# Two-block buffering of the attention weight tiles between VectorE and TensorE, with both engines' block loops regrouped in pairs and the DMA scratch resized

A Trainium2 kernel in raw Bass, reviewed for correctness before it was run.

## The reference

~~~python
import numpy as np
import jax
import jax.numpy as jnp
def _softmax(x, axis=-1):
    return jax.nn.softmax(x, axis=axis)
def _gelu(x):
    return jax.nn.gelu(x, approximate=True)
def _silu(x):
    return jax.nn.silu(x)
def _sigmoid(x):
    return jax.nn.sigmoid(x)
def _layernorm(x, axis=-1, eps=1e-05):
    m = jnp.mean(x, axis=axis, keepdims=True)
    v = jnp.var(x, axis=axis, keepdims=True)
    return (x - m) / jnp.sqrt(v + eps)
def _scatter_add(tgt, idx, src, axis=0):
    return tgt.at[idx].add(src)
def _segment_sum(src, seg, n):
    return jax.ops.segment_sum(src, seg, n)
kernel_name = 'mk_adj_preln_d2_adj_r2_9d97a6'
def setup_inputs(seed: int=0):
    np.random.seed(seed)
    _w = jnp.asarray
    def _rec_inputs():
        import jax
        import jax.numpy as jnp
        _gk = jax.random.key(seed)
        x = -0.0002928 + 1 * jax.random.normal(jax.random.fold_in(_gk, 1), (8192, 128), jnp.float32)
        _a = jax.random.bernoulli(jax.random.fold_in(_gk, 2), 0.00195312, (8192, 8192))
        _a = jnp.logical_or(_a, jnp.swapaxes(_a, -1, -2))
        _a = jnp.logical_or(_a, jnp.eye(8192, dtype=bool))
        adj = _a.astype(jnp.int32)
        return (x, adj)
    x, adj = _rec_inputs()
    def _L0_gnn_setup():
        import jax, jax.numpy as jnp
        import numpy as np
        N = 8192
        D = 128
        key = jax.random.key(seed)
        k1, k2, k3, k4 = jax.random.split(key, 4)
        x = jax.random.normal(k1, (N, D), dtype=jnp.float32)
        adj = jax.random.randint(k2, (N, N), 0, 2, dtype=jnp.int32)
        W = jax.random.normal(k3, (D, D), dtype=jnp.float32) * 0.05
        b = jax.random.normal(k4, (D,), dtype=jnp.float32) * 0.05
        return {'x': x, 'adj': adj, 'W': W, 'b': b}
    _L0_gnn_all = _L0_gnn_setup()
    _L0_gnn_in = {k: v for k, v in _L0_gnn_all.items() if k in ('W', 'b')}
    del _L0_gnn_all
    def _L1_gnn_setup():
        import jax, jax.numpy as jnp
        import numpy as np
        N = 4096
        F_IN = 128
        F_OUT = 128
        ALPHA = 0.2
        NEG_BIG = -9000000000000000.0
        key = jax.random.key(seed)
        k1, k2, k3, k4 = jax.random.split(key, 4)
        h = jax.random.normal(k1, (N, F_IN), dtype=jnp.float32)
        adj = jax.random.randint(k2, (N, N), 0, 2, dtype=jnp.int32)
        W = jax.random.normal(k3, (F_IN, F_OUT), dtype=jnp.float32) * (1.414 / np.sqrt(F_IN))
        a = jax.random.normal(k4, (2 * F_OUT, 1), dtype=jnp.float32) * (1.414 / np.sqrt(2 * F_OUT))
        return {'h': h, 'adj': adj, 'W': W, 'a': a}
    _L1_gnn_all = _L1_gnn_setup()
    _L1_gnn_in = {k: v for k, v in _L1_gnn_all.items() if k in ('W', 'a')}
    del _L1_gnn_all
    return {'x': x, 'adj': adj, 'L0_gnn_W': _L0_gnn_in['W'], 'L0_gnn_b': _L0_gnn_in['b'], 'L1_gnn_W': _L1_gnn_in['W'], 'L1_gnn_a': _L1_gnn_in['a']}
def reference(x, adj, L0_gnn_W, L0_gnn_b, L1_gnn_W, L1_gnn_a):
    import jax
    import jax.numpy as jnp
    def _L0_gnn_ref(x, adj, W, b):
        import jax, jax.numpy as jnp
        import numpy as np
        N = 8192
        D = 128
        a = (adj == 1).astype(x.dtype)
        deg = jnp.sum(a, axis=1, keepdims=True)
        agg = jnp.einsum('ij,jf->if', a, x) / deg
        return agg @ W.T + b
    def _L1_gnn_ref(h, adj, W, a):
        import jax, jax.numpy as jnp
        import numpy as np
        N = 4096
        F_IN = 128
        F_OUT = 128
        ALPHA = 0.2
        NEG_BIG = -9000000000000000.0
        wh = h @ W
        wh1 = wh @ a[:F_OUT, :]
        wh2 = wh @ a[F_OUT:, :]
        e = wh1 + wh2.T
        e = jnp.where(e > 0, e, ALPHA * e)
        e = jnp.where(adj > 0, e, NEG_BIG)
        attention = jax.nn.softmax(e, axis=-1)
        h_prime = attention @ wh
        return jax.nn.elu(h_prime)
    h = jnp.maximum(_layernorm(x, axis=-1), 0.0)
    x = x + _L0_gnn_ref(h, adj, L0_gnn_W, L0_gnn_b)
    h = jnp.maximum(_layernorm(x, axis=-1), 0.0)
    x = x + _L1_gnn_ref(h, adj, L1_gnn_W, L1_gnn_a)
    return x
_drawn_inputs = setup_inputs
def setup_inputs(seed=0):
    import zlib
    import numpy as np
    out = dict(_drawn_inputs(seed))
    spreads = {}
    factors = {}
    for name, (base, spread) in spreads.items():
        noise = np.random.default_rng([zlib.crc32(name.encode()), seed]).standard_normal(out[name].shape)
        drawn = base * np.exp(spread * noise) if base else spread * noise
        out[name] = jnp.asarray(drawn.astype(out[name].dtype))
    for name, factor in factors.items():
        out[name] = (out[name] * factor).astype(out[name].dtype)
    return out
~~~

## The kernel before

This version passed the check below.

Parts that the change does not touch are left out, as marked.

~~~python
from contextlib import ExitStack
import concourse.bass as bass
from concourse import mybir
P = 128
LEAK = 0.2
LN_EPS = 1e-5
LIFT = 36.0
H_SCALE = 2048.0
GATE = 64.0
ALU = mybir.AluOpType
ACT = mybir.ActivationFunctionType
F32 = mybir.dt.float32
F16 = mybir.dt.float16
BF16 = mybir.dt.bfloat16
U8 = mybir.dt.uint8
I32 = mybir.dt.int32
def two_layer_gnn(nc, x, adj, w0t, b0, w1, a, out):
    D = x.shape[2]
    BLOCKS = adj.shape[0]
    CHUNKS = adj.shape[1]
    TJ = adj.shape[3]
    BLK = adj.shape[4]
    JT = CHUNKS * TJ
    QUARTERS = 4
    QC = CHUNKS // QUARTERS
    ADJ_RING = 6
    EQ_RING = 2 * QC
    GT_RING = 2 * QC
    SEG = 4
    UP_SEG = 8
    STATISTICS_AT = {(0, 1): 2, (0, 3): 3}
    NORMALIZE_AT = {(0, 0): 1, (1, 0): 2, (2, 0): 3}
    HIGH_AT = {(0, 0): 1, (1, 0): 2, (2, 0): 3}
    LOW_AT = {(0, 2): 1, (1, 1): 2, (2, 1): 3}
    HW = 2 * D + 1
    YW = D + 1
    NQ = BLOCKS * QUARTERS
    assert TJ * P == BLK and BLOCKS * TJ == JT and QC == 4 and BLOCKS == CHUNKS
    strips, segments, segment_at = [], [], {}
    def add_segment(lo, hi, when):
        if hi > lo:
            segment_at.setdefault(when, []).append(len(segments))
            segments.append((len(strips), lo, hi))
    for s in range(BLOCKS - 1):
        for q in range(QUARTERS):
            add_segment((s + 1) * q // QUARTERS, (s + 1) * (q + 1) // QUARTERS, (s + 2, q))
        strips.append((s, 0, s + 1))
    upper = [BLOCKS - 1]
    while len(upper) < BLOCKS:
        n = len(upper)
        upper.append((n - 1) // 2 if n % 2 else BLOCKS - 1 - n // 2)
    assert sorted(upper) == list(range(BLOCKS))
    for n, s in enumerate(upper):
        first = s + 1 if n else 0
        for lo in range(first, BLOCKS, UP_SEG):
            add_segment(lo, min(lo + UP_SEG, BLOCKS), ("upper", n))
        strips.append((s, first, BLOCKS))
    LOWER = BLOCKS - 1
    UPPER_SEGMENTS = [z for z, (m, _, _) in enumerate(segments) if m >= LOWER]
    def unpacked_upto(z):
        return z + 1 + max(0, z + 1 - UPPER_SEGMENTS[0])
    strip_last_segment = {m: z for z, (m, _, _) in enumerate(segments)}
    units_before, n = [], 0
    for _, lo, hi in segments:
        units_before.append(n)
        n += TJ * (hi - lo)
    units_upto_strip = {m: units_before[z] + TJ * (segments[z][2] - segments[z][1])
                        for m, z in strip_last_segment.items()}
    def row_slot(m):
        return (m if m < LOWER else m - LOWER + 1) % 2
    def times_loaded(n):
        return (n + 1) // 2
    gt_dram = nc.dram_tensor("gt_bits", [BLOCKS, P, CHUNKS // 2, BLK], U8, kind="Internal").ap()
    r_dram = nc.dram_tensor("r_rows", [BLOCKS, P, BLK], F32, kind="Internal").ap()
    x1_dram = nc.dram_tensor("x1_rows", [BLOCKS, P, TJ, D], F32, kind="Internal").ap()
    low_dram = nc.dram_tensor("lower_sums", [BLOCKS, P, TJ, YW], F32, kind="Internal").ap()
    ctx = ExitStack()
    with ctx:
        def sb(name, shape, dt):
            return ctx.enter_context(nc.sbuf_tensor(name, shape, dt))
        def ps(name, shape):
            return ctx.enter_context(nc.psum_tensor(name, shape, F32))
        def sem(name):
            return ctx.enter_context(nc.semaphore(name))
        h = sb("h", [P, JT, HW], F16)
        y = sb("y", [P, JT, YW], F32)
        adj_in = sb("adj_in", [P, ADJ_RING, TJ, BLK], I32)
        eq = sb("eq", [P, EQ_RING, TJ, BLK], BF16)
        gt = sb("gt", [P, GT_RING, TJ, BLK], U8)
        bits_out = sb("bits_out", [P, 2, QC // 2, BLK], U8)
        bits_in = sb("bits_in", [P, 2, SEG // 2 + 1, BLK], U8)
        strip_mask = sb("strip_mask", [P, SEG, TJ, BLK], U8)
        prob = sb("prob", [P, TJ, BLK], F32)
        r_row = sb("r_row", [P, 2, BLK], F32)
        strip_sum = sb("strip_sum", [P, 2, TJ, YW], F32)
        low_in = sb("low_in", [P, 2, TJ, YW], F32)
        xb = sb("xb", [P, TJ, D], F32)
        x1 = sb("x1", [P, 2, TJ, D], F32)
        agg_raw = low_in[:].rearrange("p r t f -> p (r t f)")[:, 0:TJ * HW].rearrange("p (t f) -> p t f", t=TJ)
        agg = sb("agg", [P, TJ, D], F32)
        feat_t = sb("feat_t", [P, TJ, P], F32)
        stats = sb("stats", [P, JT, 6], F32)
        mean_var = sb("mean_var", [P, JT, 2], F32)
        rstd = sb("rstd", [P, JT], F32)
        rdeg = sb("rdeg", [P, TJ], F32)
        g_col = sb("g_col", [P, JT], F32)
        v_col = sb("v_col", [P, TJ], F32)
        fin_rec = sb("fin_rec", [P, 2, TJ], F32)
        ident = sb("ident", [P, P], F32)
        w0t_s = sb("w0t_s", [P, D], F32)
        w1_s = sb("w1_s", [P, D], F32)
        b_s = sb("b_s", [P, D], F32)
        a_s = sb("a_s", [P, 2, D], F32)
        wa = sb("wa", [P, 2], F32)
        wa_rep = sb("wa_rep", [P, 2, P], F32)
        ones = sb("ones", [P, P], F32)
        vmax = sb("vmax", [P, 1], F32)
        cst = sb("cst", [P, 6], F32)
        g_bias, f_bias, r_bias = cst[:, 0:1], cst[:, 1:2], cst[:, 2:3]
        gate_bias, eps, scaled_eps = cst[:, 3:4], cst[:, 4:5], cst[:, 5:6]
        adj_flat = adj_in[:].rearrange("p r t f -> p (r t f)").bitcast(U8)
        MASK_BYTES = UP_SEG * TJ * BLK
        up_mask = adj_flat[:, 0:2 * MASK_BYTES].rearrange("p (r b t f) -> p r b t f", r=2, b=UP_SEG, t=TJ)
        up_bits = adj_flat[:, 2 * MASK_BYTES:2 * MASK_BYTES + 2 * (UP_SEG // 2 + 1) * BLK].rearrange(
            "p (r b f) -> p r b f", r=2, b=UP_SEG // 2 + 1)
        def pairs_of(z):
            _, lo, hi = segments[z]
            return lo // 2, (hi + 1) // 2
        def bits_of(z):
            first, end = pairs_of(z)
            return (bits_in if segments[z][0] < LOWER else up_bits)[:, z % 2, 0:end - first, :]
        def mask_of(z):
            m, lo, hi = segments[z]
            return strip_mask[:, 0:hi - lo] if m < LOWER else up_mask[:, z % 2, 0:hi - lo]
        neg = feat_t
        pos = agg
        junk = agg
        bank = 512
        agg_ps = ps("agg_ps", [P, TJ, bank])
        strip_ps = ps("strip_ps", [P, 2, bank])
        turn_ps = ps("turn_ps", [P, bank])
        proj_ps = ps("proj_ps", [P, bank])
        def strip_banks(m):
            return strip_ps[:] if m < LOWER or (m - LOWER) % 2 == 0 else agg_ps[:, 0:2]
        def strip_out(m, i):
            return strip_banks(m)[:, i // 2, (i % 2) * YW:(i % 2 + 1) * YW]
        const_loaded = sem("const_loaded")
        x_loaded = [sem(f"x_loaded{q}") for q in range(QUARTERS)]
        adj_loaded = [sem(f"adj_loaded{r}") for r in range(ADJ_RING)]
        bits_stored = [sem(f"bits_stored{r}") for r in range(2)]
        bits_loaded = [sem(f"bits_loaded{r}") for r in range(2)]
        xblk_loaded = sem("xblk_loaded")
        rows_stored = [sem(f"rows_stored{r}") for r in range(2)]
        sums_stored = [sem(f"sums_stored{r}") for r in range(2)]
# ... lines 155 to 194 left out
        prob_made = sem("prob_made")
        prob_used = sem("prob_used")
        strip_taken = sem("strip_taken")
        rec_made = sem("rec_made")
# ... lines 199 to 203 left out
        def _(sp):
# ... lines 205 to 215 left out
            def load_bits(z):
# ... lines 217 to 222 left out
                if m == LOWER:
                    sp.wait_ge(eq_made, BLOCKS * CHUNKS)
                    sp.wait_ge(gt_made, BLOCKS * CHUNKS)
                first, end = pairs_of(z)
                sp.dma_start(bits_of(z), gt_dram[s, :, first:end, :])\
                  .then_inc(bits_loaded[z % 2], 16)
            def load_x_block(t):
# ... lines 230 to 232 left out
            def store_rows(t):
                sp.wait_ge(x1_made, t + 1)
                sp.dma_start(x1_dram[t], x1[:, t % 2]).then_inc(rows_stored[t % 2], 16)
                sp.wait_ge(r_made, t + 1)
                sp.dma_start(r_dram[t], r_row[:, t % 2, :]).then_inc(rows_stored[t % 2], 16)
            def store_sums(s):
                sp.wait_ge(strip_taken, s + 1)
                sp.dma_start(low_dram[s], strip_sum[:, s % 2]).then_inc(sums_stored[s % 2], 16)
            def load_r(n):
# ... lines 242 to 244 left out
                sp.wait_ge(prob_made, units_upto_strip[m - 2])
                sp.dma_start(r_row[:, row_slot(m), :], r_dram[upper[n]]).then_inc(r_loaded[row_slot(m)], 16)
            def load_rest(n):
                slot = row_slot(LOWER + n)
                if n >= 2:
                    sp.wait_ge(out_made, n - 1)
# ... lines 251 to 260 left out
            for t in range(BLOCKS + 1):
                for q in range(QUARTERS):
                    Q = t * QUARTERS + q
                    for z in segment_at.get(divmod(Q + 1, QUARTERS), []):
                        load_bits(z)
                    for g in range((Q + 1) * QC + ADJ_RING, (Q + 2) * QC + ADJ_RING):
                        if g < BLOCKS * CHUNKS:
                            load_adj(g)
                    if t < BLOCKS:
                        store_bits(Q)
                    if q == 3 and t < BLOCKS:
                        load_x_block(t)
                    if q == 0 and t >= 2:
                        store_rows(t - 2)
                    if q == 1 and t >= 3:
                        store_sums(t - 3)
            for n in range(BLOCKS):
# ... lines 278 to 281 left out
                if n == 0:
                    store_rows(BLOCKS - 1)
                    store_sums(LOWER - 1)
                else:
                    load_rest(n)
                if n >= 2:
# ... lines 288 to 292 left out
        def _(pool):
# ... lines 294 to 320 left out
            for n in range(BLOCKS):
                slot = row_slot(LOWER + n)
                if n == 0:
                    pool.wait_ge(rows_stored[slot], 32 * BLOCKS // 2)
                else:
                    pool.wait_ge(rest_loaded[slot], 32 * times_loaded(n))
                link(nc.gpsimd.tensor_scalar(x1[:, slot], x1[:, slot], -1.0, None, ALU.add))
                pool.wait_ge(exp_made, n + 1)
                link(nc.gpsimd.tensor_tensor(pos[:], pos[:], x1[:, slot], ALU.add))
                nc.gpsimd.tensor_tensor(pos[:], pos[:], neg[:], ALU.add).then_inc(out_made, 1)
        @block.scalar
        def _(act):
# ... lines 333 to 361 left out
            def take_strip(m):
                act.wait_ge(prob_used, units_upto_strip[m])
                if 2 <= m < LOWER + 2:
                    act.wait_ge(sums_stored[m % 2], 16 * (m // 2))
# ... lines 366 to 386 left out
            def take_turn(n):
                t, second = divmod(n, 2)
                act.wait_ge(turn_done, 3 * t + second + 1)
                if second == 0 and t >= 1:
                    act.wait_ge(turn_done, 3 * t)
                if second == 1:
                    act.wait_ge(proj_done, 2 * t + 1)
                nc.scalar.activation(feat_t[:].rearrange("p t f -> p (t f)"), turn_ps[:],
                                     ACT.Relu if second else ACT.Copy).then_inc(turn_taken, 1)
            def take_sums(t):
                act.wait_ge(eq_used, CHUNKS * (t + 1))
# ... lines 398 to 404 left out
            def factors(e):
# ... lines 406 to 412 left out
                if e >= 2:
                    act.wait_ge(rows_stored[e % 2], 32 * (e // 2))
                    act.wait_ge(prob_made, units_upto_strip[e - 2])
                nc.scalar.activation(r_row[:, e % 2, :], turn_ps[:], ACT.Relu, bias=vmax[:, 0:1]).then_inc(u_made, 1)
                act.wait_ge(u_made, e + 1)
                nc.scalar.activation(r_row[:, e % 2, :], r_row[:, e % 2, :], ACT.Exp, bias=r_bias,
                                     scale=LEAK - 1.0).then_inc(r_made, 1)
                act.wait_ge(gf_made, e + 1)
# ... lines 421 to 429 left out
            for t in range(BLOCKS + 1):
                e = t - 1
                for q in range(QUARTERS):
                    Q = t * QUARTERS + q
                    if q == 0 and e >= 0:
                        take_sums(e)
                    if q == 0 and t >= 3:
                        take_strip(t - 3)
                    if q == 1 and e >= 0:
                        take_turn(2 * e)
                    if q == 3 and e >= 0:
                        take_turn(2 * e + 1)
                    for p in range(QC):
                        gate(Q + 1, p)
                        if t == 0 and (q, p) in HIGH_AT:
                            high_half(HIGH_AT[q, p])
                        if t == 0 and (q, p) == (0, 3):
                            ln_std_of(2)
                    if q == 2 and e >= 0:
                        std(e)
                    if q == 3 and e >= 0:
                        factors(e)
                    if q == 3 and t == 0:
                        act.wait_ge(norm_made, 1)
                        nc.scalar.activation(vmax[:], turn_ps[:, 0:1], ACT.Sqrt, scale=float(D))\
# ... lines 455 to 462 left out
        def _(dve):
# ... lines 464 to 489 left out
            def low_half(q):
                n = JT // QUARTERS
                js = slice(q * n, (q + 1) * n)
                dve.wait_ge(ln_made, q + 1)
                dve.wait_ge(ln_high, q + 1)
                nc.vector.scalar_tensor_tensor(out=h[:, js, D:2 * D], in0=y[:, js, 0:D], scalar=0.0,
                                               in1=h[:, js, 0:D], op0=ALU.max, op1=ALU.subtract)\
                    .then_inc(h_made, 1)
            def equal(Q, p):
                g = Q * QC + p
                if Q < NQ:
                    dve.wait_ge(adj_loaded[g % ADJ_RING], 16 * (g // ADJ_RING + 1))
                    if g >= EQ_RING:
                        dve.wait_ge(eq_used, g - EQ_RING + 1)
                    nc.vector.tensor_scalar(eq[:, g % EQ_RING], adj_in[:, g % ADJ_RING], 1.0, None,
                                            ALU.is_equal).then_inc(eq_made, 1)
            def pack(Q):
                dve.wait_ge(gt_made, QC * (Q + 1))
                if Q >= 2:
                    dve.wait_ge(bits_stored[Q % 2], 16 * (Q // 2))
                half = slice((Q % 2) * QC, (Q % 2 + 1) * QC)
                g4 = gt[:, half].rearrange("p c (h k) f -> p (c h) k f", k=2).bitcast(I32)
                nc.vector.scalar_tensor_tensor(out=g4[:, :, 0, :], in0=g4[:, :, 0, :], scalar=1, in1=g4[:, :, 1, :],
                                               op0=ALU.logical_shift_left,
                                               op1=ALU.bitwise_or).then_inc(pairs_made, 1)
                dve.wait_ge(pairs_made, Q + 1)
                g2 = gt[:, half].bitcast(I32)
                nc.vector.scalar_tensor_tensor(out=g2[:, :, 0, :], in0=g2[:, :, 0, :], scalar=2,
                                               in1=g2[:, :, 2, :], op0=ALU.logical_shift_left,
                                               op1=ALU.bitwise_or).then_inc(quads_made, 1)
                dve.wait_ge(quads_made, Q + 1)
                nc.vector.scalar_tensor_tensor(out=bits_out[:, Q % 2].bitcast(I32), in0=g2[:, 0::2, 0, :],
                                               scalar=TJ, in1=g2[:, 1::2, 0, :], op0=ALU.logical_shift_left,
                                               op1=ALU.bitwise_or).then_inc(bits_made, 1)
            def unpack(z):
                m, lo, hi = segments[z]
                s = strips[m][0]
                dve.wait_ge(bits_loaded[z % 2], 16 * (z // 2 + 1))
                reused = z - 1 if m < LOWER else z - 2
                if m >= LOWER and reused < UPPER_SEGMENTS[0]:
                    dve.wait_ge(gt_made, BLOCKS * CHUNKS)
                    dve.wait_ge(eq_made, BLOCKS * CHUNKS)
                elif reused >= 0:
                    dve.wait_ge(prob_made, units_before[reused + 1])
                unpack_tiles(z, range(TJ) if m < LOWER else range(TJ // 2))
            def unpack_tiles(z, tiles):
                _, lo, hi = segments[z]
                first_pair = pairs_of(z)[0]
                for k in tiles:
                    for odd in (0, 1):
                        first = lo + (odd - lo) % 2
                        n = len(range(first, hi, 2))
                        if n:
                            pair = first // 2 - first_pair
                            last = nc.vector.tensor_scalar(
                                mask_of(z)[:, first - lo::2, k, :].bitcast(I32),
                                bits_of(z)[:, pair:pair + n, :].bitcast(I32),
                                TJ * (1 - odd) + TJ - 1 - k, 0x01010101, ALU.logical_shift_right, ALU.bitwise_and)
                last.then_inc(masks_made, 1)
            def unpack_rest(z):
                unpack_tiles(z, range(TJ // 2, TJ))
            def weights(z, b):
                m, lo, hi = segments[z]
                s = strips[m][0]
                if isinstance(b, int) and b == 0:
                    if m <= LOWER:
                        dve.wait_ge(r_made, s + 1)
                    else:
                        dve.wait_ge(r_loaded[row_slot(m)], 16 * times_loaded(m - LOWER))
                    dve.wait_ge(masks_made, unpacked_upto(z))
                for k in range(TJ):
                    if units_before[z] > 0 or (isinstance(b, int) and b > 0):
                        dve.wait_ge(prob_used, b * TJ + (units_before[z] + k - TJ + 1))
                    nc.vector.scalar_tensor_tensor(
                        out=prob[:, k, :], in0=r_row[:, row_slot(m), :],
                        scalar=g_col[:, bass.ds(b * TJ + (lo * TJ + k), 1)],
                        in1=mask_of(z)[:, bass.ds(b, 1), k, :].rearrange("p o f -> p (o f)"),
                        op0=ALU.max, op1=ALU.mult).then_inc(prob_made, 1)
            def residual_norm(e):
                dve.wait_ge(agg_made, e + 1)
                link(nc.vector.reciprocal(rdeg[:], agg_raw[:, :, 2 * D]))
                dve.wait_ge(proj_done, 2 * e + 1)
                dve.wait_ge(xb_made, e + 1)
                if e >= 2:
                    dve.wait_ge(rows_stored[e % 2], 32 * (e // 2))
                for i in range(TJ):
                    last = nc.vector.scalar_tensor_tensor(out=x1[:, e % 2, i, :], in0=proj_ps[:, i * D:(i + 1) * D],
                                                          scalar=rdeg[:, i:i + 1], in1=xb[:, i, :],
                                                          op0=ALU.mult, op1=ALU.add)
                last.then_inc(x1_made, 1)
                dve.wait_ge(x1_made, e + 1)
                for i in range(TJ):
                    last = nc.vector.bn_stats(stats[:, i, :], x1[:, e % 2, i, :])
                link(last)
                for i in range(TJ):
                    last = nc.vector.bn_aggr(mean_var[:, i, :], stats[:, i, :])
                last.then_inc(dev_ready, 1)
            def second_norm(e):
                dve.wait_ge(dev_ready, e + 1)
                dve.wait_ge(std_made, e + 1)
                link(nc.vector.reciprocal(rstd[:, 0:TJ], rstd[:, 0:TJ]))
                for i in range(TJ):
                    last = nc.vector.tensor_scalar(agg[:, i, :], x1[:, e % 2, i, :], mean_var[:, i, 0:1],
                                                   rstd[:, i:i + 1], ALU.subtract, ALU.mult)
                last.then_inc(h1_made, 1)
            def logits(e):
                dve.wait_ge(proj_done, 2 * e + 2)
                if e >= 1:
                    dve.wait_ge(gf_made, e)
                for i in range(TJ):
                    last = nc.vector.tensor_tensor_reduce(junk[:, i, :], proj_ps[:, i * D:(i + 1) * D], a_s[:, 1, :],
                                                          1.0, 0.0, ALU.mult, ALU.add, v_col[:, i:i + 1])
                last.then_inc(v_made, 1)
            def invert(n):
                m = LOWER + n
                dve.wait_ge(strip_taken, m + 1)
                total = strip_sum[:, m % 2]
                if n >= 1:
                    dve.wait_ge(rest_loaded[row_slot(m)], 32 * times_loaded(n))
                    link(nc.vector.tensor_tensor(total, total, low_in[:, row_slot(m)], ALU.add))
                    dve.wait_ge(exp_made, n)
                link(nc.vector.reciprocal(fin_rec[:, 0, :], total[:, :, D]))
                nc.vector.tensor_scalar(fin_rec[:, 1, :], fin_rec[:, 0, :], -1.0, None,
                                        ALU.mult).then_inc(rec_made, 1)
            statistics(0)
            equal(0, 0)
            statistics(1)
            equal(0, 1)
            invert_std(0)
            normalize(0)
            equal(0, 2)
            low_half(0)
            equal(0, 3)
            for t in range(BLOCKS + 1):
                e = t - 1
                for q in range(QUARTERS):
                    Q = t * QUARTERS + q
                    z = segment_at.get((t, q), [None])[0]
                    blocks = 0 if z is None else segments[z][2] - segments[z][1]
                    for p in range(QC):
                        equal(Q + 1, p)
                        if t == 0:
                            if (q, p) in STATISTICS_AT:
                                statistics(STATISTICS_AT[q, p])
                            if (q, p) == (1, 0):
                                invert_std(2)
                            if (q, p) in NORMALIZE_AT:
                                normalize(NORMALIZE_AT[q, p])
                            if (q, p) in LOW_AT:
                                low_half(LOW_AT[q, p])
                        if e >= 0:
                            if (q, p) == (2, 0):
                                residual_norm(e)
                            if (q, p) == (2, 2):
                                second_norm(e)
                            if (q, p) == (3, 3):
                                logits(e)
                        if p == 0 and blocks:
                            unpack(z)
                        if p == 2 and t < BLOCKS:
                            pack(Q)
                        if p < blocks:
                            weights(z, p)
                    if t == 0 and q == 3:
                        dve.wait_ge(const_loaded, 16 * 5)
                        for k in range(2):
                            link(nc.vector.tensor_tensor_reduce(junk[:, k, :], w1_s[:], a_s[:, k, :], 1.0, 0.0,
                                                                ALU.mult, ALU.add, wa[:, k:k + 1]))
                            last = nc.vector.tensor_scalar(wa_rep[:, k, :], ones[:], wa[:, k:k + 1], None, ALU.mult)
                        last.then_inc(wa_made, 1)
                        dve.wait_ge(norm_taken, 1)
                        nc.vector.tensor_scalar(cst[:, 0:1], vmax[:], LEAK - 1.0, LIFT, ALU.mult,
                                                ALU.add).then_inc(vmax_made, 1)
                        nc.vector.tensor_scalar(cst[:, 1:2], vmax[:], -LEAK, LIFT, ALU.mult,
                                                ALU.add).then_inc(vmax_made, 1)
            unpack(UPPER_SEGMENTS[0])
            unpack_rest(UPPER_SEGMENTS[0])
            for z in UPPER_SEGMENTS:
                m, lo, hi = segments[z]
                s = strips[m][0]
                following = z + 1 if z + 1 < len(segments) else None
                n = hi - lo
                before = m - LOWER - 1 if lo == strips[m][1] and m > LOWER else None
                if n > 1:
                    weights(z, 0)
                    if before is not None:
                        invert(before)
                if n > 3:
                    with dve.Fori(1, n - 1) as b:
                        weights(z, b)
                else:
                    for b in range(1, n - 1):
                        weights(z, b)
                if following is not None:
                    unpack(following)
                weights(z, n - 1)
                if following is not None:
                    unpack_rest(following)
                if n == 1 and before is not None:
                    invert(before)
            invert(BLOCKS - 1)
        @block.tensor
        def _(pe):
            def aggregate(Q, c, first=False, last=False):
                q = Q % QUARTERS
                pe.wait_ge(eq_made, c + (Q * QC + 1))
                for k in range(TJ):
                    for i in range(TJ):
                        mm = nc.tensor.matmul(
                            agg_ps[:, i, 0:HW],
                            eq[:, bass.ds(c + (Q * QC) % EQ_RING, 1), k,
                               i * P:(i + 1) * P].rearrange("p o f -> p (o f)"),
                            h[:, bass.ds(c * TJ + (q * QC * TJ + k), 1), :].rearrange("p o f -> p (o f)"),
                            start=(first and k == 0), stop=(last and k == TJ - 1))
                mm.then_inc(eq_used, 1)
            def attend(z, b, first=False, last=False):
                m, lo, _ = segments[z]
                for k in range(TJ):
                    pe.wait_ge(prob_made, b * TJ + (units_before[z] + k + 1))
                    for i in range(TJ):
                        mm = nc.tensor.matmul(
                            strip_out(m, i), prob[:, k, i * P:(i + 1) * P],
                            y[:, bass.ds(b * TJ + (lo * TJ + k), 1), :].rearrange("p o f -> p (o f)"),
                            start=(first and k == 0 and i % 2 == 0), stop=(last and k == TJ - 1),
                            skip_group_check=True)
                    mm.then_inc(prob_used, 1)
            def quarter(Q, z, middle):
                chunks = 0 if Q is None else QC
                blocks = 0 if z is None else segments[z][2] - segments[z][1]
                ends = {}
                if Q is not None:
                    if Q < QUARTERS:
                        pe.wait_ge(h_made, Q + 1)
                    if Q % QUARTERS == 0:
                        ends.setdefault(0, {})["agg_first"] = True
                        if Q:
                            pe.wait_ge(agg_taken, Q // QUARTERS)
                    if Q % QUARTERS == QUARTERS - 1:
                        ends.setdefault(QC - 1, {})["agg_last"] = True
                if z is not None:
                    m, lo, hi = segments[z]
                    s, first_block, end_block = strips[m]
                    if lo == first_block:
                        ends.setdefault(0, {})["strip_first"] = True
                    if hi == end_block:
                        ends.setdefault(blocks - 1, {})["strip_last"] = True
                def position(p, has_block, end):
                    if chunks:
                        aggregate(Q, p, end.get("agg_first", False), end.get("agg_last", False))
                    if has_block:
                        if "strip_first" in end:
                            if m == LOWER + 1:
                                pe.wait_ge(agg_taken, BLOCKS)
                            elif m >= 1:
                                pe.wait_ge(strip_taken, m if m <= LOWER else m - 1)
                            pe.wait_ge(y_made, s + 1 if m < LOWER else BLOCKS)
                        attend(z, p, "strip_first" in end, "strip_last" in end)
                p, total = 0, max(chunks, blocks)
                while p < total:
                    if middle and p == total // 2:
                        middle()
                    stop = p + 1
                    while stop < total and not chunks and p not in ends and stop not in ends and (stop < blocks) == (p < blocks) \
                            and not (middle and stop == total // 2):
                        stop += 1
                    if stop - p == 1:
                        position(p, p < blocks, ends.get(p, {}))
                    else:
                        with pe.Fori(p, stop) as c:
                            position(c, p < blocks, {})
                    p = stop
            def turn(n):
                e, second = divmod(n, 2)
                pe.wait_ge(h1_made if second else agg_made, e + 1)
                if second:
                    pe.wait_ge(turn_taken, 2 * e + 1)
                elif e >= 1:
                    pe.wait_ge(u_made, e)
                else:
                    pe.wait_ge(norm_taken, 1)
                for i in range(TJ):
                    mm = nc.tensor.transpose(turn_ps[:, i * P:(i + 1) * P], agg[:, i, :], ident[:])
                mm.then_inc(turn_done, 1)
            def project(n):
                e, second = divmod(n, 2)
                pe.wait_ge(turn_taken, n + 1)
                if second:
                    pe.wait_ge(x1_made, e + 1)
                elif e >= 1:
                    pe.wait_ge(y_made, e)
                for i in range(TJ):
                    mm = nc.tensor.matmul(proj_ps[:, i * D:(i + 1) * D], feat_t[:, i, :],
                                          (w1_s if second else w0t_s)[:], start=True, stop=True)
                mm.then_inc(proj_done, 1)
            pe.wait_ge(ident_made, 1)
            for t in range(BLOCKS + 1):
                e = t - 1
                for q in range(QUARTERS):
                    z = segment_at.get((t, q), [None])[0]
                    def project_first():
                        project(2 * e)
                    def project_second():
                        project(2 * e + 1)
                        nc.tensor.matmul(turn_ps[:], wa_rep[:, 0, :], feat_t[:].rearrange("p t f -> p (t f)"),
                                         start=True, stop=True).then_inc(turn_done, 1)
                    middle = {1: project_first, 3: project_second}.get(q) if e >= 0 else None
                    quarter(t * QUARTERS + q if t < BLOCKS else None, z, middle)
                    if e >= 0 and q in (0, 2):
                        turn(2 * e + q // 2)
                    if t == 0 and q == 3:
                        pe.wait_ge(const_loaded, 16 * 5)
                        pe.wait_ge(wa_made, 1)
                        nc.tensor.matmul(turn_ps[:, 0:1], wa_rep[:, 1, :], wa[:, 1:2],
                                         start=True, stop=True).then_inc(norm_made, 1)
            for z in UPPER_SEGMENTS:
                quarter(None, z, None)
def kernel(x, adj, L0_gnn_W, L0_gnn_b, L1_gnn_W, L1_gnn_a):
    import numpy as np
    import concourse.bacc as bacc
    from concourse.bass_utils import run_bass_kernel_spmd
    n, d = x.shape
    blocks, tj, p = 16, 4, 128
    chunks = n // (tj * p)
    blk = n // blocks
    a5 = np.ascontiguousarray(adj.reshape(blocks, blk, chunks, tj, p).transpose(0, 2, 4, 3, 1))
    arrays = {
        "in_x": np.ascontiguousarray(x).reshape(n // p, p, d),
        "in_adj": a5,
        "in_w0t": np.ascontiguousarray(L0_gnn_W.T),
        "in_b0": np.ascontiguousarray(L0_gnn_b),
        "in_w1": np.ascontiguousarray(L1_gnn_W),
        "in_a": np.ascontiguousarray(L1_gnn_a).reshape(2, d),
    }
    nc = bacc.Bacc("TRN2", target_bir_lowering=False, num_devices=1,
                   dynamic_dma_scratch_size=4096)
    args = [nc.dram_tensor(k, v.shape, mybir.dt.from_np(v.dtype), kind="ExternalInput").ap() for k, v in arrays.items()]
    out = nc.dram_tensor("out_rows", (n // p, p, d), F32, kind="ExternalOutput").ap()
    two_layer_gnn(nc, *args, out)
    r = run_bass_kernel_spmd(nc, [arrays], core_ids=[0])
    return r.results[0]["out_rows"].reshape(n, d)
~~~

## The change

The change gives `prob` a second half, so that VectorE can write the masked attention weights of one block while TensorE still multiplies the block before it. The half is the parity of the global block number, and the wait on `prob_used` is relaxed from one block back to two. Since a half must be a build-time index, the runtime loops on both engines now step over two blocks per trip. The DMA scratch is cut from 4,096 to 2,048.

~~~diff
--- before.py
+++ after.py
@@ -65,8 +65,10 @@
         units_before.append(n)
         n += TJ * (hi - lo)
     units_upto_strip = {m: units_before[z] + TJ * (segments[z][2] - segments[z][1])
                         for m, z in strip_last_segment.items()}
+    def prob_half(z, b):
+        return (units_before[z] // TJ + b) % 2
     def row_slot(m):
         return (m if m < LOWER else m - LOWER + 1) % 2
     def times_loaded(n):
         return (n + 1) // 2
@@ -89,9 +91,9 @@
         gt = sb("gt", [P, GT_RING, TJ, BLK], U8)
         bits_out = sb("bits_out", [P, 2, QC // 2, BLK], U8)
         bits_in = sb("bits_in", [P, 2, SEG // 2 + 1, BLK], U8)
         strip_mask = sb("strip_mask", [P, SEG, TJ, BLK], U8)
-        prob = sb("prob", [P, TJ, BLK], F32)
+        prob = sb("prob", [P, 2, TJ, BLK], F32)
         r_row = sb("r_row", [P, 2, BLK], F32)
         strip_sum = sb("strip_sum", [P, 2, TJ, YW], F32)
         low_in = sb("low_in", [P, 2, TJ, YW], F32)
         xb = sb("xb", [P, TJ, D], F32)
@@ -547,9 +549,9 @@
                                 TJ * (1 - odd) + TJ - 1 - k, 0x01010101, ALU.logical_shift_right, ALU.bitwise_and)
                 last.then_inc(masks_made, 1)
             def unpack_rest(z):
                 unpack_tiles(z, range(TJ // 2, TJ))
-            def weights(z, b):
+            def weights(z, b, half):
                 m, lo, hi = segments[z]
                 s = strips[m][0]
                 if isinstance(b, int) and b == 0:
                     if m <= LOWER:
@@ -557,12 +559,12 @@
                     else:
                         dve.wait_ge(r_loaded[row_slot(m)], 16 * times_loaded(m - LOWER))
                     dve.wait_ge(masks_made, unpacked_upto(z))
                 for k in range(TJ):
-                    if units_before[z] > 0 or (isinstance(b, int) and b > 0):
-                        dve.wait_ge(prob_used, b * TJ + (units_before[z] + k - TJ + 1))
+                    if not isinstance(b, int) or units_before[z] + b * TJ >= 2 * TJ:
+                        dve.wait_ge(prob_used, b * TJ + (units_before[z] + k - 2 * TJ + 1))
                     nc.vector.scalar_tensor_tensor(
-                        out=prob[:, k, :], in0=r_row[:, row_slot(m), :],
+                        out=prob[:, half, k, :], in0=r_row[:, row_slot(m), :],
                         scalar=g_col[:, bass.ds(b * TJ + (lo * TJ + k), 1)],
                         in1=mask_of(z)[:, bass.ds(b, 1), k, :].rearrange("p o f -> p (o f)"),
                         op0=ALU.max, op1=ALU.mult).then_inc(prob_made, 1)
             def residual_norm(e):
@@ -648,9 +650,9 @@
                             unpack(z)
                         if p == 2 and t < BLOCKS:
                             pack(Q)
                         if p < blocks:
-                            weights(z, p)
+                            weights(z, p, prob_half(z, p))
                     if t == 0 and q == 3:
                         dve.wait_ge(const_loaded, 16 * 5)
                         for k in range(2):
                             link(nc.vector.tensor_tensor_reduce(junk[:, k, :], w1_s[:], a_s[:, k, :], 1.0, 0.0,
@@ -670,20 +672,21 @@
                 following = z + 1 if z + 1 < len(segments) else None
                 n = hi - lo
                 before = m - LOWER - 1 if lo == strips[m][1] and m > LOWER else None
                 if n > 1:
-                    weights(z, 0)
+                    weights(z, 0, prob_half(z, 0))
                     if before is not None:
                         invert(before)
-                if n > 3:
-                    with dve.Fori(1, n - 1) as b:
-                        weights(z, b)
-                else:
-                    for b in range(1, n - 1):
-                        weights(z, b)
+                pairs = (n - 2) // 2
+                if pairs > 1:
+                    with dve.Fori(0, pairs) as pair:
+                        weights(z, pair * 2 + 1, prob_half(z, 1))
+                        weights(z, pair * 2 + 2, prob_half(z, 2))
+                for b in range(1 + 2 * pairs if pairs > 1 else 1, n - 1):
+                    weights(z, b, prob_half(z, b))
                 if following is not None:
                     unpack(following)
-                weights(z, n - 1)
+                weights(z, n - 1, prob_half(z, n - 1))
                 if following is not None:
                     unpack_rest(following)
                 if n == 1 and before is not None:
                     invert(before)
@@ -701,15 +704,15 @@
                                i * P:(i + 1) * P].rearrange("p o f -> p (o f)"),
                             h[:, bass.ds(c * TJ + (q * QC * TJ + k), 1), :].rearrange("p o f -> p (o f)"),
                             start=(first and k == 0), stop=(last and k == TJ - 1))
                 mm.then_inc(eq_used, 1)
-            def attend(z, b, first=False, last=False):
+            def attend(z, b, half, first=False, last=False):
                 m, lo, _ = segments[z]
                 for k in range(TJ):
                     pe.wait_ge(prob_made, b * TJ + (units_before[z] + k + 1))
                     for i in range(TJ):
                         mm = nc.tensor.matmul(
-                            strip_out(m, i), prob[:, k, i * P:(i + 1) * P],
+                            strip_out(m, i), prob[:, half, k, i * P:(i + 1) * P],
                             y[:, bass.ds(b * TJ + (lo * TJ + k), 1), :].rearrange("p o f -> p (o f)"),
                             start=(first and k == 0 and i % 2 == 0), stop=(last and k == TJ - 1),
                             skip_group_check=True)
                     mm.then_inc(prob_used, 1)
@@ -732,9 +735,9 @@
                     if lo == first_block:
                         ends.setdefault(0, {})["strip_first"] = True
                     if hi == end_block:
                         ends.setdefault(blocks - 1, {})["strip_last"] = True
-                def position(p, has_block, end):
+                def position(p, half, has_block, end):
                     if chunks:
                         aggregate(Q, p, end.get("agg_first", False), end.get("agg_last", False))
                     if has_block:
                         if "strip_first" in end:
@@ -742,23 +745,25 @@
                                 pe.wait_ge(agg_taken, BLOCKS)
                             elif m >= 1:
                                 pe.wait_ge(strip_taken, m if m <= LOWER else m - 1)
                             pe.wait_ge(y_made, s + 1 if m < LOWER else BLOCKS)
-                        attend(z, p, "strip_first" in end, "strip_last" in end)
+                        attend(z, p, half, "strip_first" in end, "strip_last" in end)
                 p, total = 0, max(chunks, blocks)
                 while p < total:
                     if middle and p == total // 2:
                         middle()
                     stop = p + 1
-                    while stop < total and not chunks and p not in ends and stop not in ends and (stop < blocks) == (p < blocks) \
-                            and not (middle and stop == total // 2):
+                    while stop < total and not chunks and p not in ends and stop not in ends:
                         stop += 1
-                    if stop - p == 1:
-                        position(p, p < blocks, ends.get(p, {}))
+                    pairs = (stop - p) // 2
+                    if pairs > 1:
+                        with pe.Fori(0, pairs) as pair:
+                            position(pair * 2 + p, prob_half(z, p), True, {})
+                            position(pair * 2 + (p + 1), prob_half(z, p + 1), True, {})
+                        p += 2 * pairs
                     else:
-                        with pe.Fori(p, stop) as c:
-                            position(c, p < blocks, {})
-                    p = stop
+                        position(p, prob_half(z, p) if p < blocks else None, p < blocks, ends.get(p, {}))
+                        p += 1
             def turn(n):
                 e, second = divmod(n, 2)
                 pe.wait_ge(h1_made if second else agg_made, e + 1)
                 if second:
@@ -820,9 +825,9 @@
         "in_w1": np.ascontiguousarray(L1_gnn_W),
         "in_a": np.ascontiguousarray(L1_gnn_a).reshape(2, d),
     }
     nc = bacc.Bacc("TRN2", target_bir_lowering=False, num_devices=1,
-                   dynamic_dma_scratch_size=4096)
+                   dynamic_dma_scratch_size=2048)
     args = [nc.dram_tensor(k, v.shape, mybir.dt.from_np(v.dtype), kind="ExternalInput").ap() for k, v in arrays.items()]
     out = nc.dram_tensor("out_rows", (n // p, p, d), F32, kind="ExternalOutput").ap()
     two_layer_gnn(nc, *args, out)
     r = run_bass_kernel_spmd(nc, [arrays], core_ids=[0])
~~~

## The check

The check is the build for the chip, then a run in the instruction-level simulator with its race detector on. The run must end, and the outputs must be finite and agree with the reference within bounds. The ways it can end:

A. it passes
B. a data race: two accesses to the same memory (SBUF, PSUM or DRAM) that nothing orders, a PSUM bank conflict among them
C. a semaphore race: a wait that different increments can meet, or an increment or clear that is not ordered with a wait and can change what the wait sees
D. deadlock or hang: instructions wait on each other for ever, whether the build finds the cycle, the simulator stops, or the run times out
E. NaN or inf turns up in an output or on the way
F. wrong values: finite, but they differ from the reference by more than the check allows
G. a read of memory that was never written or still holds another tile's data, or an access out of bounds
H. the build refuses the kernel: no space, an operand or instruction that the hardware rules do not allow, or a check of the builder such as low-precision accumulation
I. the chip stops the program with an error

## The review, before the run

**`prob` slots.** VectorE writes `prob[:, half, k, :]` and TensorE reads it. `units_before[z]` is always a multiple of TJ = 4, so `prob_half` is the parity of the global block number. For unit u = units_before + 4b + k, the writer waits for `prob_used` >= u - 7. That is exactly the matmul group that last read this half and k. The reader waits for `prob_made` >= u + 1. The wait is skipped only for the first eight units, which have no earlier reader. Safe.

**Other buffers under a faster VectorE.** `strip_mask`, `up_mask` and `r_row` are recycled on `prob_made`, which counts completed VectorE reads, so they do not depend on the looser wait. `g_col` is covered by `r_made` as before; strip 0 already ran without any `prob_used` wait. The banks of `strip_banks` are guarded by `strip_taken` and `agg_taken`, and `take_strip` still waits for the strip's full `prob_used` count. No lost ordering was found.

**VectorE pair loop.** For n = 8, `pairs` = 3, so the loop covers b = 1..6 and b = 7 follows alone. For n = 7 the loop covers 1..4 and the tail covers 5. For n = 4 or less everything is unrolled. For n = 1 the range is empty. Each trip advances two blocks, so the halves stay fixed. Counts match.

**SBUF space.** The listed tensors come to about 223,800 bytes per partition. With 2,048 of scratch that is about 225,850, against 229,376 of active SBUF. It fits. Whether the smaller scratch is accepted cannot be seen here, but no shown Pool code issues a DMA.

**TensorE loop in `quarter`.** This place deserves the least trust. The old extension of `stop` ended with `and not (middle and stop == total // 2)`, so that `p` always landed on the midpoint and `middle()` ran. The new condition is only `while stop < total and not chunks and p not in ends and stop not in ends`.

While t < 16, `chunks` is 4, so `stop` stays at p + 1 and `middle` runs at p = 2. At t = 16 `Q` is None and `chunks` is 0, but e = 15, so `middle` is still set for q = 1 and q = 3. Strip 14 supplies the segments 0..3, 3..7, 7..11 and 11..15.

- q = 3 covers 11..15, and `ends` holds position 3. From p = 0, `stop` reaches 3 and `pairs` is 1. Positions are emitted singly and p = 2 is reached, so `project_second` runs.
- q = 1 covers 3..7. It is neither the strip's first nor its last segment, so `ends` is empty. From p = 0, `stop` runs to 4 and `pairs` is 2. `pe.Fori(0, pairs)` takes all four blocks, and `p += 2 * pairs` makes p = 4. The test `p == total // 2` is only made at p = 0, so `project_first`, which is `project(30)`, is never emitted.

**Consequence.** `project(0)` to `project(29)` leave `proj_done` at 30. At t = 16, q = 2, p = 0, VectorE runs `residual_norm(15)`, which waits `dve.wait_ge(proj_done, 2 * e + 1)`, that is 31. It stands before that quarter's `unpack` and `weights`.

TensorE moves on to the q = 2 segment and waits in `attend` for `prob_made` counts that VectorE has not reached. The only later increment, `project(31)`, lies behind that wait and behind `turn(31)`, which waits for `h1_made` >= 16. That count comes from `second_norm(15)`, which follows `residual_norm(15)` on VectorE. The two engines wait on each other for ever, and ScalarE, Pool and SP stall behind them.

**Numerics and indices.** The arithmetic is unchanged. `pair * 2 + 1` stays within the mask and `y` ranges. Nothing before t = 16 looks racy, so the hang should be the first failure.

Chances: A 2%, B 2%, C 1%, D 91%, E 0%, F 1%, G 1%, H 2%, I 0%.

Forecast: D

## The result

The version deadlocked.

~~~text
DeadlockException: Deadlock detected!
simulate(): machine quiescent with 7 timeline(s) still parked — deadlock:
  core 0 I-1273: parked on SemWait { wait: SyncWait { sync_type: semaphore, id: 146, ant_name: Some("masks_made"), wait_mode: sem_ge_imm, wait_value: Some(53), wait_reg: None }, receive_overhead_ns: 0 }
  core 0 I-1699: parked on SemWait { wait: SyncWait { sync_type: semaphore, id: 117, ant_name: Some("rows_stored1"), wait_mode: sem_ge_imm, wait_value: Some(256), wait_reg: None }, receive_overhead_ns: 35 }
  core 0 I-1701: parked on DeviceAcquire { device: Engine { engine: Pool, component: WAIT_STAGE }, role: OTHER, parts: DeviceParts { mask: 65535, mode: 0 } }
  core 0 I-19988: parked on SemWait { wait: SyncWait { sync_type: semaphore, id: 162, ant_name: Some("prob_made"), wait_mode: sem_ge_reg, wait_value: None, wait_reg: Some("PE_tmp_16447") }, receive_overhead_ns: 12 }
  core 0 I-3042: parked on SemWait { wait: SyncWait { sync_type: semaphore, id: 154, ant_name: Some("dev_ready"), wait_mode: sem_ge_imm, wait_value: Some(16), wait_reg: None }, receive_overhead_ns: 8 }
  core 0 I-3044: parked on DeviceAcquire { device: Engine { engine: Activation, component: WAIT_STAGE }, role: OTHER, parts: DeviceParts { mask: 65535, mode: 0 } }
  core 0 I-6720: parked on SemWait { wait: SyncWait { sync_type: semaphore, id: 152, ant_name: Some("proj_done"), wait_mode: sem_ge_imm, wait_value: Some(31), wait_reg: None }, receive_overhead_ns: 11 }
  Core 0: DVE waits for PE, PE waits for DVE.
  The program has branches, so an instruction said to be still to come may never run.
  Core 0: DVE is stuck at I-6720 (EventSemaphore, just before kernel.py:578): proj_done (Sem152) is 30 and must be >= 31. PE I-16624 (Matmult, kernel.py:786) would add 1, but comes 90 instructions after I-19988, where PE is stuck.
  Core 0: PE is stuck at I-19988 (FusedRegOps, just before kernel.py:713): prob_made (Sem162) is 448 and must be >= 449. DVE I-6748 (TensorScalarPtr, kernel.py:565) would add 1, but comes 23 instructions after I-6720, where DVE is stuck; 383 more instructions would add to it.
  Core 0: PL is stuck at I-1699 (TensorScalarPtr, kernel.py:329): rows_stored1 (Sem117) is 224 and must be >= 256. SP I-1282 (DMACopy, kernel.py:237) would add 16, but comes 5 instructions after I-1273, where SP is stuck; 1 more instruction would add to it.
[cut]
~~~

## The repair

A later version passed the same check. Against the failing version:

~~~diff
--- before.py
+++ after.py
@@ -746,19 +746,20 @@
                             elif m >= 1:
                                 pe.wait_ge(strip_taken, m if m <= LOWER else m - 1)
                             pe.wait_ge(y_made, s + 1 if m < LOWER else BLOCKS)
                         attend(z, p, half, "strip_first" in end, "strip_last" in end)
                 p, total = 0, max(chunks, blocks)
                 while p < total:
                     if middle and p == total // 2:
                         middle()
                     stop = p + 1
-                    while stop < total and not chunks and p not in ends and stop not in ends:
+                    while stop < total and not chunks and p not in ends and stop not in ends \
+                            and not (middle and stop == total // 2):
                         stop += 1
                     pairs = (stop - p) // 2
                     if pairs > 1:
                         with pe.Fori(0, pairs) as pair:
                             position(pair * 2 + p, prob_half(z, p), True, {})
                             position(pair * 2 + (p + 1), prob_half(z, p + 1), True, {})
                         p += 2 * pairs
                     else:
                         position(p, prob_half(z, p) if p < blocks else None, p < blocks, ends.get(p, {}))
~~~

## Why

**The fault.** In `quarter`, the TensorE loop calls `middle()` only under `if middle and p == total // 2:`. That works only if `p` stops on the midpoint. The old extension of `stop` guaranteed it with `and not (middle and stop == total // 2)`. The change dropped that clause and left `while stop < total and not chunks and p not in ends and stop not in ends:`.

For t < 16, `chunks` is 4. `stop` stays at p + 1, and `p` passes through 2 every time. At t = 16, `Q` is None and `chunks` is 0, but e = 15, so `middle` is still set at q = 1 and q = 3. Strip 14 gives the segments 0..3, 3..7, 7..11 and 11..15.

- At q = 1, segment 3..7 is neither the first nor the last of its strip, so `ends` is empty. `stop` runs from 1 to 4 and `pairs` is 2. The loop takes all four blocks, and `p += 2 * pairs` jumps from 0 to 4. `project_first`, that is `project(30)`, is never emitted.
- At q = 3, `ends` holds position 3, so `stop` halts at 3 and `pairs` is 1. Positions come singly, p = 2 is reached, and `project(31)` survives.

**How the message arises.** `project(0)` to `project(29)` leave `proj_done` at 30. On VectorE at t = 16, (q, p) = (2, 0), `residual_norm(15)` stands before that quarter's `unpack` and `weights`. It waits for `proj_done` >= 2 * 15 + 1 = 31. This is the tool's DVE line.

On TensorE, the q = 2 segment comes after the missing projection and before `turn(31)` and `project(31)`. Strips 0 to 13 hold 105 blocks, or 420 units. Strip 14's first two segments add 7 blocks, or 28 units. The segment therefore starts at unit 448, and its first `attend` wait asks for 449. The tool reports `prob_made` at 448, needing 449, with the value held in a register. That fits the first trip of the `Fori` which this segment also uses.

So VectorE, ahead of the `weights` that would raise `prob_made`, waits for TensorE. TensorE, ahead of its last `proj_done` increment, waits for VectorE. The tool names one remaining `proj_done` increment, and 30 + 1 is 31 where sixteen blocks of two projections need 32. That single later increment also waits on `x1_made` >= 16, which `residual_norm(15)` itself makes.

The other stalls follow. ScalarE's `dev_ready` of 16 comes from `residual_norm(15)`. Pool needs 32 * 16 // 2 = 256 on `rows_stored1`. The seven odd blocks 1 to 13 gave 224, and block 15 gives the rest. SP's wait for 53 on `masks_made` fits the unpack of the q = 2 segment, the 53rd. The SP lines holding that wait are left out.

**The repair.** It puts the clause back. At q = 1 the extension stops at 2, `pairs` is 1, positions 0 and 1 are emitted singly, and `middle()` runs at p = 2. This is a cure: the missing matmuls return, and the later version passed the same check.

The other dropped clause, `(stop < blocks) == (p < blocks)`, was not restored. With `chunks` at 0, `total` equals `blocks`, so it was always true there. The two halves of `prob`, the wait two blocks back, VectorE's paired loop and the smaller scratch are unchanged by the repair, so they alone do not cause the deadlock.

The failing run stopped before the upper strips. It says nothing of them in this version. Part of the message is cut.

## On a chip

Yes: `project(30)` is missing from TensorE's instruction stream, so the two engines would wait on each other on the chip as well. The Trainium skill's page "Debugging Trainium Hangs" gives an unsatisfiable set of semaphore waits as a usual cause of a kernel hang, with `NRT_TIMEOUT` as one way it is reported. This rests on that page and the code; not run on a chip.

## The review in hindsight

The review was right in cause and letter. The deciding step was to read the dropped clause as the thing that made `p` land on the midpoint, and then to look for the one round where `chunks` is 0 while `middle` is still set.

Working q = 1 and q = 3 separately mattered. The first loses its projection, while the second keeps it only because `ends` holds position 3. The predicted wait of 31 against 30 and the TensorE wait in the q = 2 `attend` are what the tool printed. It did not compute the 448 and 449, but nothing hung on that.

The points it closed as safe (the parity of the halves, the counts of VectorE's pair loop, the SBUF space) agree with the repaired version, which kept them and passed.

## What to carry to other kernels

When a loop is regrouped into larger steps, find every action that fires at one exact index, and check that the index is still visited for each segment length and each set of boundaries. Read every dropped clause of a grouping condition for what else relied on it: here one was redundant and the other kept a projection in the program. Pay special attention to the last drain round, where one kind of work has ended while another is still due. Then compare the total increments each engine emits with the highest value any wait asks for.
